# A change to a kernel

A Trainium2 kernel in Tile for eight cores. Each change is traced through the code before it is run; then its result is given, and at the end why.

## The inputs

From the reference program:

~~~python
kernel_name = 'mk_decoder_preln_d1_seqx_r2_07b9dd'
~~~

The reference program's inputs, by name, type and shape, before any split over the cores:

~~~text
x: bfloat16 [2, 2048, 512]
ctx_1024: bfloat16 [2, 154, 512]
L0_attn_w_qkv: bfloat16 [512, 1536]
L0_attn_proj_matrix: bfloat16 [16, 32, 128]
L0_attn_w_out: bfloat16 [512, 512]
L0_attn_b_out: bfloat16 [512]
L0_xattn_Wq: bfloat16 [512, 512]
L0_xattn_bq: bfloat16 [512]
L0_xattn_Wk: bfloat16 [512, 512]
L0_xattn_bk: bfloat16 [512]
L0_xattn_Wv: bfloat16 [512, 512]
L0_xattn_bv: bfloat16 [512]
L0_xattn_Wo: bfloat16 [512, 512]
L0_xattn_bo: bfloat16 [512]
L0_ffn_router_w: bfloat16 [512, 8]
L0_ffn_w_gate: bfloat16 [8, 512, 256]
L0_ffn_w_up: bfloat16 [8, 512, 256]
L0_ffn_w_down: bfloat16 [8, 256, 512]
L0_ffn_ws_gate: bfloat16 [512, 512]
L0_ffn_ws_up: bfloat16 [512, 512]
L0_ffn_ws_down: bfloat16 [512, 512]
~~~

## The kernel

This version passes the check below.

~~~python
from contextlib import ExitStack
import concourse.bass as bass
from concourse import mybir
F32 = mybir.dt.float32
BF16 = mybir.dt.bfloat16
AF = mybir.ActivationFunctionType
ALU = mybir.AluOpType
AX = mybir.AxisListType
GROUP = [list(range(8))]
T = 512
NT = 4
NH = 2
TH = T // NH
TPH = NT // NH
D = 512
KC = 4
H = 16
SK = 154
KP = 160
SCALE = 1.0 / (32.0 ** 0.5)
W4 = 15
B8 = 6
def input_shard_spec():
    return {
        "x": ("core_a", ("core_b", "hbm"), None),
        "ctx_1024": ("core_a", None, None),
    }
def kernel(tc, ins, outs):
    nc = tc.nc
    out = outs[0]
    pid_v = nc.vector.partition_id()
    with ExitStack() as st:
        wp = st.enter_context(tc.sbuf_pool(name="wp", bufs=1))
        sp = st.enter_context(tc.sbuf_pool(name="sp", bufs=1))
        tp = st.enter_context(tc.sbuf_pool(name="tp", bufs=2))
        pp = st.enter_context(tc.psum_pool(name="pp", bufs=4))
        def ps2(name="ps"):
            return pp.tile([128, 2, 512], F32, name=name, tag="ps", bufs=3)
        def pf(name="pf"):
            return pp.tile([128, 512], F32, name=name, tag="pf", bufs=2)
        def pfb(name="pfb"):
            return pp.tile([128, 8, 128], BF16, name=name, tag="pf", bufs=2)
        def w4(name):
            return wp.tile([128, 4, 512], BF16, name=name, tag="w4", bufs=W4)
        def b8(name, shape):
            return sp.tile([128] + shape, BF16, name=name, tag="b8", bufs=B8)
        nc.scalar.preload_act_table_set("natural_log_exp_and_others")
        x_sb = wp.tile([128, NT, D], BF16, name="x_sb")
        xv = ins["x"][0].rearrange("(t p) d -> p t d", p=128)
        for t in range(NT):
            nc.sync.dma_start(out=x_sb[:, t, :], in_=xv[:, t, :])
        w_k, w_v, w_q = w4("w_k"), w4("w_v"), w4("w_q")
        wv = ins["L0_attn_w_qkv"].rearrange("(c p) o -> p c o", p=128)
        nc.scalar.dma_start(out=w_k[:], in_=wv[:, :, 512:1024])
        def load_w(name, key, eng):
            t_ = w4(name)
            eng.dma_start(out=t_[:], in_=ins[key].rearrange("(c p) o -> p c o", p=128))
            return t_
        wk_n = load_w("wk_n", "L0_xattn_Wk", nc.scalar)
        eps5 = wp.tile([128, 1], F32, name="eps5")
        nc.vector.memset(eps5[:], 1e-5)
        eps8 = wp.tile([128, 1], F32, name="eps8")
        nc.vector.memset(eps8[:], 1e-8)
        identf = wp.tile([128, 128], F32, name="identf")
        ident = wp.tile([128, 128], BF16, name="ident")
        nc.gpsimd.memset(identf[:], 1.0)
        nc.gpsimd.affine_select(out=identf[:], in_=identf[:], pattern=[[-1, 128]], compare_op=ALU.is_equal,
                                fill=0.0, base=0, channel_multiplier=1)
        nc.vector.tensor_copy(ident[:], identf[:])
        bd = wp.tile([128, 4, 4, 128], BF16, name="bd")
        nc.gpsimd.memset(bd[:].rearrange("p g j f -> p (g j f)").bitcast(F32), 0.0)
        prc = wp.tile([128, 4, 128], BF16, name="prc")
        pv_ = ins["L0_attn_proj_matrix"].rearrange("(g j) d f -> j d g f", j=4)
        nc.sync.dma_start(out=w_v[:], in_=wv[:, :, 1024:1536])
        for j in range(4):
            nc.sync.dma_start(out=bd[32 * j:32 * j + 32, :, j, :], in_=pv_[j])
        nc.sync.dma_start(out=w_q[:], in_=wv[:, :, 0:512])
        for j in range(4):
            nc.sync.dma_start(out=prc[32 * j:32 * j + 32, :, :], in_=pv_[j])
        ctx_sb = wp.tile([128, 2, D], BF16, name="ctx_sb")
        nc.gpsimd.dma_start(out=ctx_sb[:, 0, :], in_=ins["ctx_1024"][0, 0:128, :])
        nc.gpsimd.dma_start(out=ctx_sb[0:26, 1, :], in_=ins["ctx_1024"][0, 128:154, :])
        wv_n = load_w("wv_n", "L0_xattn_Wv", nc.sync)
        wq_n = load_w("wq_n", "L0_xattn_Wq", nc.sync)
        wo_n = load_w("wo_n", "L0_xattn_Wo", nc.sync)
        wout = load_w("wout", "L0_attn_w_out", nc.sync)
        bq_r = wp.tile([128, 4], BF16, name="bq_r")
        bk_r = wp.tile([128, 4], BF16, name="bk_r")
        nc.gpsimd.dma_start(out=bq_r[:], in_=ins["L0_xattn_bq"].rearrange("(g p) -> p g", p=128))
        nc.gpsimd.dma_start(out=bk_r[:], in_=ins["L0_xattn_bk"].rearrange("(g p) -> p g", p=128))
        brow = wp.tile([1, 3, D], BF16, name="brow")
        for i, k in enumerate(("L0_xattn_bv", "L0_attn_b_out", "L0_xattn_bo")):
            nc.gpsimd.dma_start(out=brow[:, i, :], in_=ins[k][:].unsqueeze(0))
        rw = wp.tile([128, KC, 8], BF16, name="rw")
        nc.gpsimd.dma_start(out=rw[:], in_=ins["L0_ffn_router_w"].rearrange("(c p) e -> p c e", p=128))
        ones = wp.tile([128, 128], BF16, name="ones")
        nc.gpsimd.memset(ones[:], 1.0)
        onesT = wp.tile([128, 128], BF16, name="onesT")
        nc.gpsimd.memset(onesT[:], 0.0)
        for j in range(4):
            nc.gpsimd.memset(onesT[32 * j:32 * j + 26, 32 * j:32 * j + 32], 1.0)
        id4 = wp.tile([128, 4], BF16, name="id4")
        oneh = wp.tile([128, 4, 128], BF16, name="oneh")
        oneht = wp.tile([128, 4, 4, 32], BF16, name="oneht")
        nc.gpsimd.memset(oneht[:], 0.0)
        for j in range(4):
            nc.gpsimd.tensor_copy(id4[32 * j:32 * j + 32, :], identf[32 * j:32 * j + 32, 32 * j:32 * j + 4])
        nc.gpsimd.tensor_copy(oneh[:], id4[:].unsqueeze(2).to_broadcast([128, 4, 128]))
        for j in range(4):
            nc.gpsimd.tensor_copy(oneht[32 * j:32 * j + 32, :, j, 0:26],
                                  id4[32 * j:32 * j + 32, :].unsqueeze(2).to_broadcast([32, 4, 26]))
        nm_all = wp.tile([128, NT, 4, 32], BF16, name="nm_all")
        nc.gpsimd.memset(nm_all[:], 0.0)
        ctxT = wp.tile([128, KC, SK], BF16, name="ctxT")
        ctxR = wp.tile([128, KC, 4, 32], BF16, name="ctxR")
        nc.gpsimd.memset(ctxR[:], 0.0)
        ktl = wp.tile([128, 4, 4, 32], BF16, name="ktl")
        nc.gpsimd.memset(ktl[:], 0.0)
        vt = wp.tile([128, 4, 4, 32], BF16, name="vt")
        nc.gpsimd.memset(vt[:], 0.0)
        def ln_tile(src, t, dst, eng):
            s6 = tp.tile([128, 6], F32, name="s6", bufs=4)
            mv = tp.tile([128, 2], F32, name="mv", bufs=4)
            rs = tp.tile([128, 1], F32, name="rs", bufs=4)
            nc.vector.bn_stats(out=s6[:], in_=src[:, t, :])
            nc.vector.bn_aggr(out=mv[:], in_=s6[:])
            nc.scalar.activation(out=rs[:], in_=mv[:, 1:2], func=AF.Ln, bias=eps5[:])
            nc.scalar.activation(out=rs[:], in_=rs[:], func=AF.Exp, scale=-0.5)
            xh = tp.tile([128, D], BF16, name="xh")
            nc.vector.tensor_scalar(out=xh[:], in0=src[:, t, :], scalar1=mv[:, 0:1], scalar2=rs[:],
                                    op0=ALU.subtract, op1=ALU.mult)
            ps = pfb("psT")
            for c in range(KC):
                nc.tensor.transpose(out=ps[:, c, :], in_=xh[:, c * 128:(c + 1) * 128], identity=ident[:])
            if eng == 0:
                nc.scalar.copy(out=dst, in_=ps[:, 0:4, :])
            else:
                nc.vector.tensor_copy(dst, ps[:, 0:4, :])
        xT1 = w4("xT1")
        kT = w4("kT")
        for hf in range(2):
            cs = slice(hf * TH, (hf + 1) * TH)
            for i in range(2):
                t = 2 * hf + i
                ln_tile(x_sb, t, xT1[:, :, t * 128:(t + 1) * 128], 0)
            ps = ps2("ps_k")
            for g in range(4):
                for c in range(KC):
                    nc.tensor.matmul(ps[:, g // 2, (g % 2) * TH:(g % 2 + 1) * TH], w_k[:, c, g * 128:(g + 1) * 128], xT1[:, c, cs],
                                     start=c == 0, stop=c == KC - 1)
            for gp in range(2):
                o, i_ = kT[:, 2 * gp:2 * gp + 2, cs], ps[:, gp, :].rearrange("p (g t) -> p g t", g=2)
                if gp == 0:
                    nc.vector.tensor_copy(o, i_)
                else:
                    nc.scalar.copy(out=o, in_=i_)
        va = sp.tile([128, NT, H, 33], BF16, name="va")
        nc.gpsimd.memset(va[:, :, :, 32:33], 1.0)
        def elu1(dst, ps, on_act):
            a = tp.tile([128, 1056], F32, name="elu_a")[:, 0:1024]
            e = tp.tile([128, 1024], BF16, name="elu_e")
            pfl = ps[:].rearrange("p a b -> p (a b)")
            if on_act:
                nc.scalar.activation(out=a, in_=pfl, func=AF.Abs)
                nc.scalar.activation(out=e[:], in_=a, func=AF.Exp, scale=-1.0)
            else:
                nc.vector.tensor_scalar(out=a, in0=pfl, scalar1=0.0, scalar2=None, op0=ALU.min)
                nc.scalar.activation(out=e[:], in_=a, func=AF.Exp)
            nc.vector.scalar_tensor_tensor(out=dst, in0=pfl, scalar=1.0, in1=e[:], op0=ALU.add, op1=ALU.max)
        kf = [b8("kf%d" % i, [2, 4, 512]) for i in range(2)]
        for t in range(NT):
            for gp in range(2):
                ps = ps2("ps_kf")
                for i in range(2):
                    g = 2 * gp + i
                    nc.tensor.matmul(ps[:, i, :], kT[:, g, t * 128:(t + 1) * 128], bd[:, g].rearrange("p j f -> p (j f)"),
                                     start=True, stop=True)
                elu1(kf[t // 2][:, t % 2, 2 * gp:2 * gp + 2, :].rearrange("p a b -> p (a b)"), ps, gp == 0)
            ps = pf("ps_v")
            for c in range(KC):
                nc.tensor.matmul(ps[:], xT1[:, c, t * 128:(t + 1) * 128], w_v[:, c, :], start=c == 0, stop=c == KC - 1)
            nc.scalar.copy(out=va[:, t, :, 0:32], in_=ps[:].rearrange("p (h d) -> p h d", h=H))
        kvp = ps2("ps_kv")
        for h in range(H):
            o = kvp[:, h // 8, (h % 8) * 33:(h % 8) * 33 + 33]
            for t in range(NT):
                nc.tensor.matmul(o, kf[t // 2][:, t % 2, h // 4, (h % 4) * 128:(h % 4) * 128 + 128], va[:, t, h, :],
                                 start=t == 0, stop=t == NT - 1)
        kv_mine = sp.tile([128, 528], BF16, name="kv_mine")
        nc.vector.tensor_copy(kv_mine[:].rearrange("p (b c) -> p b c", b=2), kvp[:, :, 0:264])
        kv_all = b8("kv_all", [8, 528])
        with tc.collective(replica_groups=GROUP, shared_outs=[kv_all[:]], sems=1) as cc:
            (recv,) = cc.sems
            inc = cc.remote_dma_broadcast_einops(kv_all[:], kv_mine[:], remote_sem=recv, repeat="R p f -> S p R f")
            cc.wait_inc(recv, inc, acquire=[kv_all[:]])
        def idx(g, j):
            return g // 2 * 8 + j // 2 * 4 + j % 2 * 2 + g % 2
        def quad(fn, name):
            for gp in range(2):
                pair = [ps2(name), ps2(name)]
                for i in range(2):
                    for j in range(4):
                        fn(2 * gp + i, j, pair[j // 2][:, j % 2, i * TH:(i + 1) * TH])
                yield gp, pair
        qT = w4("qT")
        for gp in range(2):
            ps = ps2("ps_q")
            for i in range(2):
                g = 2 * gp + i
                for c in range(KC):
                    nc.tensor.matmul(ps[:, i, :], w_q[:, c, g * 128:(g + 1) * 128], xT1[:, c, :],
                                     start=c == 0, stop=c == KC - 1)
            nc.scalar.copy(out=qT[:, 2 * gp:2 * gp + 2, :], in_=ps[:])
        def qfeat(hf):
            qf = b8("qf%d" % hf, [H, TH])
            def mm(g, j, o):
                r = slice(32 * j, 32 * j + 32)
                nc.tensor.matmul(o, prc[r, g, :], qT[r, g, hf * TH:(hf + 1) * TH], start=True, stop=True, tile_position=(32 * j, 0))
            for gp, pair in quad(mm, "ps_qf"):
                for jp in range(2):
                    k = gp * 8 + jp * 4
                    elu1(qf[:, k:k + 4, :].rearrange("p a b -> p (a b)"), pair[jp], jp == 0)
            return qf
        qf0 = qfeat(0)
        def transpose_w(src, nm):
            wt = w4(nm)
            for cp in range(2):
                ps = pfb("psw")
                for c in range(2):
                    for o in range(4):
                        nc.tensor.transpose(out=ps[:, c * 4 + o, :], in_=src[:, o, (2 * cp + c) * 128:(2 * cp + c + 1) * 128], identity=ident[:])
                o_, i_ = wt[:, 2 * cp:2 * cp + 2, :], ps[:].rearrange("p (c o) f -> p c (o f)", c=2)
                if cp == 0:
                    nc.scalar.copy(out=o_, in_=i_)
                else:
                    nc.vector.tensor_copy(o_, i_)
            return wt
        ps = pfb("psctx")
        for c in range(KC):
            nc.tensor.transpose(out=ps[:, c, :], in_=ctx_sb[:, 0, c * 128:(c + 1) * 128], identity=ident[:])
            nc.tensor.transpose(out=ps[:, 4 + c, 0:26], in_=ctx_sb[0:26, 1, c * 128:(c + 1) * 128], identity=ident[0:26, 0:26])
        nc.scalar.copy(out=ctxT[:, :, 0:128], in_=ps[:, 0:4, :])
        nc.vector.tensor_copy(ctxT[:, :, 128:154], ps[:, 4:8, 0:26])
        for j in range(4):
            nc.gpsimd.tensor_copy(ctxR[:, :, j, 0:26], ctxT[:, :, 128:154])
        wkT = transpose_w(wk_n, "wkT")
        wvT = transpose_w(wv_n, "wvT")
        wqT = transpose_w(wq_n, "wqT")
        woT = transpose_w(wo_n, "woT")
        bq_f = wp.tile([128, 4], F32, name="bq_f")
        bk_f = wp.tile([128, 4], F32, name="bk_f")
        nc.gpsimd.tensor_copy(bq_f[:], bq_r[:])
        nc.gpsimd.tensor_copy(bk_f[:], bk_r[:])
        kx = wp.tile([128, 4, KP], BF16, name="kx")
        ps = ps2("ps_xk")
        for g in range(4):
            for c in range(KC):
                nc.tensor.matmul(ps[:, g // 2, (g % 2) * SK:(g % 2 + 1) * SK], wkT[:, c, g * 128:(g + 1) * 128], ctxT[:, c, :],
                                 start=c == 0, stop=c == KC - 1)
        for g in range(4):
            nc.scalar.activation(out=kx[:, g, 0:SK], in_=ps[:, g // 2, (g % 2) * SK:(g % 2 + 1) * SK], func=AF.Identity, bias=bk_f[:, g:g + 1])
        for j in range(4):
            nc.gpsimd.tensor_copy(ktl[32 * j:32 * j + 32, :, j, 0:26], kx[32 * j:32 * j + 32, :, 128:154])
        v_m = wp.tile([128, 512], BF16, name="v_m")
        ps = ps2("ps_xv")
        for c in range(KC):
            nc.tensor.matmul(ps[:, 0, :], ctxT[:, c, 0:128], wvT[:, c, :], start=c == 0, stop=False)
        nc.tensor.matmul(ps[:, 0, :], ones[0:1, :], brow[:, 0, :], start=False, stop=True)
        for c in range(KC):
            nc.tensor.matmul(ps[:, 1, :], ctxR[:, c].rearrange("p j i -> p (j i)"), wvT[:, c, :], start=c == 0, stop=False)
        nc.tensor.matmul(ps[:, 1, :], ones[0:1, :], brow[:, 0, :], start=False, stop=True)
        nc.scalar.copy(out=v_m[:], in_=ps[:, 0, :])
        for j in range(4):
            nc.vector.tensor_copy(vt[32 * j:32 * j + 26, :, j, :],
                                  ps[32 * j:32 * j + 26, 1, :].rearrange("p (g j d) -> p g j d", g=4, j=4)[:, :, j, :])
        gv = ins["L0_ffn_w_gate"].rearrange("e (c p) f -> p e c f", p=128)
        uv = ins["L0_ffn_w_up"].rearrange("e (c p) f -> p e c f", p=128)
        dv = ins["L0_ffn_w_down"].rearrange("(q e) (c p) d -> q p (e c) d", q=4, p=128)
        sg = load_w("sg", "L0_ffn_ws_gate", nc.sync)
        su = load_w("su", "L0_ffn_ws_up", nc.sync)
        wgu = []
        for e in range(8):
            w_ = wp.tile([128, 2, KC, 256], BF16, name="wgu%d" % e, tag="w4", bufs=W4)
            nc.sync.dma_start(out=w_[:, 0], in_=gv[:, e])
            nc.sync.dma_start(out=w_[:, 1], in_=uv[:, e])
            wgu.append(w_)
        sd = load_w("sd", "L0_ffn_ws_down", nc.sync)
        wd = []
        for q in range(4):
            w_ = w4("wd%d" % q)
            nc.sync.dma_start(out=w_[:], in_=dv[q])
            wd.append(w_)
        base = nc.vector.snap(pid_v & 4)
        s01 = tp.tile([128, 1056], F32, name="s01", tag="elu_a")[:].rearrange("p (a b) -> p a b", a=2)
        kv = sp.tile([128, H, 33], BF16, name="kv")
        nc.vector.tensor_tensor(out=s01, in0=kv_all[:, bass.ds(base, 2), :], in1=kv_all[:, bass.ds(base + 2, 2), :], op=ALU.add)
        nc.vector.tensor_tensor(out=kv[:].rearrange("p h c -> p (h c)"), in0=s01[:, 0, :], in1=s01[:, 1, :], op=ALU.add)
        ksb = sp.tile([128, H, 32], BF16, name="ksb")
        nc.vector.tensor_copy(ksb[:], kv[:, :, 32:33].to_broadcast([128, H, 32]))
        x1 = sp.tile([128, NT, D], F32, name="x1")
        def normalise(dst, ps, eps):
            dn = tp.tile([128, 512], F32, name="dn")
            if eps:
                nc.scalar.activation(out=dn[:], in_=ps[:, 1, :], func=AF.Ln, bias=eps8[:])
            else:
                nc.scalar.activation(out=dn[:], in_=ps[:, 1, :], func=AF.Ln)
            nc.scalar.activation(out=dn[:], in_=dn[:], func=AF.Exp, scale=-1.0)
            nc.vector.tensor_tensor(out=dst, in0=ps[:, 0, :], in1=dn[:], op=ALU.mult)
        def project(aT, i, w, row, dst, res):
            ps = pf("ps_o")
            nc.tensor.matmul(ps[:], ones[0:1, :], brow[:, row, :], start=True, stop=False)
            for g in range(4):
                nc.tensor.matmul(ps[:], aT[:, g, i * 128:(i + 1) * 128], w[:, g, :], start=False, stop=g == 3)
            nc.vector.tensor_tensor(out=dst, in0=ps[:], in1=res, op=ALU.add)
        HF = range(NH)
        S = [dict() for _ in HF]
        def st_attn(hf):
            aT = S[hf]["aT"] = sp.tile([128, 4, TH], BF16, name="aT", tag="aT", bufs=3)
            qf = S[hf]["qf"]
            for gp in range(2):
                ps = ps2("ps_at")
                for b in range(2):
                    for i in range(2):
                        for j in range(4):
                            g = 2 * gp + i
                            h = 4 * g + j
                            nc.tensor.matmul(ps[32 * j:32 * j + 32, b, i * TH:(i + 1) * TH], ksb[:, h, :] if b else kv[:, h, 0:32],
                                             qf[:, idx(g, j), :], start=True, stop=True, tile_position=(0, 32 * j))
                normalise(aT[:, 2 * gp:2 * gp + 2, :].rearrange("p a b -> p (a b)"), ps, True)
        def st_out1(hf):
            for i in range(TPH):
                t = hf * TPH + i
                project(S[hf]["aT"], i, wout, 1, x1[:, t, :], x_sb[:, t, :])
        def st_ln(hf):
            xT = S[hf]["xT"] = sp.tile([128, KC, TH], BF16, name="xTn", tag="xT", bufs=4)
            for i in range(TPH):
                ln_tile(x1, hf * TPH + i, xT[:, :, i * 128:(i + 1) * 128], i)
        def st_q2(hf):
            q2 = S[hf]["q2"] = sp.tile([128, 4, TH], BF16, name="q2", tag="q2", bufs=2)
            xT2 = S[hf]["xT"]
            for gp in range(2):
                ps = pf("ps_q2")
                for i in range(2):
                    g = 2 * gp + i
                    for c in range(KC):
                        nc.tensor.matmul(ps[:, i * TH:(i + 1) * TH], wqT[:, c, g * 128:(g + 1) * 128], xT2[:, c, :], start=c == 0, stop=c == KC - 1)
                if gp == 0:
                    nc.vector.tensor_tensor(out=q2[:, 0:2, :], in0=ps[:].rearrange("p (g t) -> p g t", g=2),
                                            in1=bq_f[:, 0:2].unsqueeze(2).to_broadcast([128, 2, TH]), op=ALU.add)
                else:
                    for i in range(2):
                        g = 2 * gp + i
                        nc.scalar.activation(out=q2[:, g, :], in_=ps[:, i * TH:(i + 1) * TH], func=AF.Identity, bias=bq_f[:, g:g + 1])
        def st_max(hf):
            nmT = S[hf]["nmT"] = sp.tile([128, TH], BF16, name="nmT", tag="nmT", bufs=2)
            q2 = S[hf]["q2"]
            for i in range(TPH):
                t = hf * TPH + i
                for gp in range(2):
                    pair = [ps2("ps_s"), ps2("ps_s")]
                    for k in range(2):
                        g = 2 * gp + k
                        for j in range(4):
                            r = slice(32 * j, 32 * j + 32)
                            nc.tensor.matmul(pair[j // 2][:, j % 2, k * SK:(k + 1) * SK], q2[r, g, i * 128:(i + 1) * 128], kx[r, g, 0:SK],
                                             start=True, stop=True, tile_position=(32 * j, 0))
                    for jp in range(2):
                        nc.vector.tensor_reduce(out=nm_all[:, t, 2 * jp:2 * jp + 2, 2 * gp:2 * gp + 2],
                                                in_=pair[jp][:, :, 0:308].rearrange("p i (h k) -> p i h k", h=2),
                                                axis=AX.X, op=ALU.max, negate=True)
                pt = pfb("ps_nm")
                nc.tensor.transpose(out=pt[:, 0, :], in_=nm_all[:, t].rearrange("p j r -> p (j r)"), identity=ident[:])
                nc.scalar.copy(out=nmT[:, i * 128:(i + 1) * 128], in_=pt[:, 0, :])
        def st_prob(hf):
            PT = S[hf]["PT"] = b8("PT%d" % hf, [H, TH])
            q2, nmT = S[hf]["q2"], S[hf]["nmT"]
            def mm(g, j, o):
                r = slice(32 * j, 32 * j + 32)
                nc.tensor.matmul(o, kx[r, g, 0:128], q2[r, g, :], start=True, stop=False, tile_position=(32 * j, 0))
                nc.tensor.matmul(o, oneh[r, g, :], nmT[r, :], start=False, stop=True, tile_position=(32 * j, 0))
            for gp, pair in quad(mm, "ps_st"):
                for jp in range(2):
                    k = gp * 8 + jp * 4
                    nc.scalar.activation(out=PT[:, k:k + 4, :].rearrange("p a b -> p (a b)"), in_=pair[jp][:].rearrange("p a b -> p (a b)"),
                                         func=AF.Exp, scale=SCALE)
            PTt = S[hf]["PTt"] = sp.tile([128, 4, TH], BF16, name="PTt", tag="PTt", bufs=2)
            ps = ps2("ps_stt")
            for g in range(4):
                o = ps[:, g // 2, (g % 2) * TH:(g % 2 + 1) * TH]
                nc.tensor.matmul(o, ktl[:, g].rearrange("p j i -> p (j i)"), q2[:, g, :], start=True, stop=False)
                nc.tensor.matmul(o, oneht[:, g].rearrange("k j i -> k (j i)"), nmT[:], start=False, stop=True)
            nc.scalar.activation(out=PTt[:].rearrange("p a b -> p (a b)"), in_=ps[:].rearrange("p a b -> p (a b)"), func=AF.Exp, scale=SCALE)
        def st_pv(hf):
            a2T = S[hf]["a2T"] = sp.tile([128, 4, TH], BF16, name="a2T", tag="aT", bufs=3)
            PT, PTt = S[hf]["PT"], S[hf]["PTt"]
            for gp in range(2):
                ps = ps2("ps_pv")
                for b in range(2):
                    for i in range(2):
                        g = 2 * gp + i
                        nc.tensor.matmul(ps[:, b, i * TH:(i + 1) * TH], onesT[:] if b else vt[:, g].rearrange("p j d -> p (j d)"),
                                         PTt[:, g, :], start=i == 0, stop=False, skip_group_check=True)
                for b in range(2):
                    for i in range(2):
                        for j in range(4):
                            g = 2 * gp + i
                            h = 4 * g + j
                            nc.tensor.matmul(ps[32 * j:32 * j + 32, b, i * TH:(i + 1) * TH], ones[:, 0:32] if b else v_m[:, h * 32:h * 32 + 32],
                                             PT[:, idx(g, j), :], start=False, stop=True, tile_position=(0, 32 * j), skip_group_check=True)
                normalise(a2T[:, 2 * gp:2 * gp + 2, :].rearrange("p a b -> p (a b)"), ps, False)
        def st_out2(hf):
            for i in range(TPH):
                t = hf * TPH + i
                project(S[hf]["a2T"], i, woT, 2, x1[:, t, :], x1[:, t, :])
        def st_router(hf):
            xT3 = S[hf]["xT"]
            wr = S[hf]["wr"] = sp.tile([128, TPH, 8], BF16, name="wr", tag="wr", bufs=2)
            for i in range(TPH):
                ps = pf("ps_r")
                for c in range(KC):
                    nc.tensor.matmul(ps[:, 0:8], xT3[:, c, i * 128:(i + 1) * 128], rw[:, c, :], start=c == 0, stop=c == KC - 1)
                m8 = tp.tile([128, 8], F32, name="m8")
                nmx = tp.tile([128, 1], F32, name="nmx")
                ex = tp.tile([128, 8], F32, name="ex")
                sm = tp.tile([128, 1], F32, name="sm")
                rc = tp.tile([128, 1], F32, name="rc")
                mk = tp.tile([128, 8], F32, name="mk")
                nc.vector.max(out=m8[:], in_=ps[:, 0:8])
                nc.vector.tensor_scalar(out=nmx[:], in0=m8[:, 0:1], scalar1=-1.0, scalar2=None, op0=ALU.mult)
                nc.scalar.activation(out=ex[:], in_=ps[:, 0:8], func=AF.Exp, bias=nmx[:], accum_out=sm[:])
                nc.vector.reciprocal(out=rc[:], in_=sm[:])
                nc.vector.tensor_scalar(out=mk[:], in0=ps[:, 0:8], scalar1=m8[:, 5:6], scalar2=rc[:], op0=ALU.is_ge, op1=ALU.mult)
                nc.vector.tensor_tensor(out=wr[:, i, :], in0=ex[:], in1=mk[:], op=ALU.mult)
        def st_wb(hf):
            wr = S[hf]["wr"]
            wb = S[hf]["wb"] = sp.tile([128, 8, TH], BF16, name="wb", tag="wb", bufs=2)
            for ep in range(2):
                ps = ps2("ps_wb")
                for i in range(4):
                    for t in range(TPH):
                        c0 = (i % 2) * TH + t * 128
                        nc.tensor.matmul(ps[:, i // 2, c0:c0 + 128], wr[:, t, 4 * ep + i:4 * ep + i + 1].to_broadcast([128, 128]),
                                         ident[:], start=True, stop=True)
                nc.scalar.copy(out=wb[:, 4 * ep:4 * ep + 4, :].rearrange("p a b -> p (a b)"), in_=ps[:].rearrange("p a b -> p (a b)"))
        NF = 20
        def lhs(ft, up):
            if ft < 4:
                w = su if up else sg
                return lambda c: w[:, c, ft * 128:(ft + 1) * 128]
            e, f = divmod(ft - 4, 2)
            return lambda c: wgu[e][:, up, c, f * 128:(f + 1) * 128]
        def up_mm(ps, ft, xT3):
            for b in range(2):
                lw = lhs(ft, b)
                for c in range(KC):
                    nc.tensor.matmul(ps[:, b * TH:(b + 1) * TH], lw(c), xT3[:, c, :], start=c == 0, stop=c == KC - 1)
        def up_glu(xT3, wb):
            hh = [b8("hh%d" % k, [NF // 2, TH]) for k in range(2)]
            for q in range(NF // 2):
                ps = ps2("ps_gu2")
                for f in range(2):
                    up_mm(ps[:, f, :], 2 * q + f, xT3)
                s = tp.tile([128, 2, TH], BF16, name="silu")
                nc.scalar.activation(out=s[:], in_=ps[:, :, 0:TH], func=AF.Silu)
                if q >= 2:
                    s2 = tp.tile([128, 2, TH], BF16, name="silu_w")
                    nc.gpsimd.tensor_tensor(out=s2[:], in0=s[:], in1=wb[:, q - 2:q - 1, :].to_broadcast([128, 2, TH]), op=ALU.mult)
                    s = s2
                nc.vector.tensor_tensor(out=hh[q // 5][:, 2 * (q % 5):2 * (q % 5) + 2, :], in0=ps[:, :, TH:2 * TH], in1=s[:], op=ALU.mult)
            return lambda ft, i: hh[ft // 10][:, ft % 10, i * 128:(i + 1) * 128]
        outv = out[:].flatten_outer_dims().rearrange("(r t p) d -> t p r d", r=8, t=NT)
        def down(hf, i, h, c0=0, c1=D):
            t = hf * TPH + i
            ps = pf("ps_y")
            for ft in range(NF):
                w = sd[:, ft, c0:c1] if ft < 4 else wd[(ft - 4) // 4][:, (ft - 4) % 4, c0:c1]
                nc.tensor.matmul(ps[:, 0:c1 - c0], h(ft, i), w, start=ft == 0, stop=ft == NF - 1)
            y = tp.tile([128, c1 - c0], BF16, name="y%d" % (c1 - c0), bufs=3 if c1 - c0 == D else 2)
            nc.vector.tensor_tensor(out=y[:], in0=ps[:, 0:c1 - c0], in1=x1[:, t, c0:c1], op=ALU.add)
            return t, c0, c1, y
        def send(ys):
            yall = [b8("yall%d_%d" % (t, c0), [8, c1 - c0]) for t, c0, c1, _ in ys]
            with tc.collective(replica_groups=GROUP, shared_outs=[a[:] for a in yall], sems=len(ys)) as cc:
                incs = [cc.remote_dma_broadcast_einops(a[:], y[3][:], remote_sem=s, repeat="R p f -> S p R f")
                        for a, y, s in zip(yall, ys, cc.sems)]
                for a, inc, s in zip(yall, incs, cc.sems):
                    cc.wait_inc(s, inc, acquire=[a[:]])
            for a, (t, c0, c1, y) in zip(yall, ys):
                nc.sync.dma_start(out=outv[t][:, :, c0:c1], in_=a[:])
        S[0]["qf"] = qf0
        st_attn(0)
        S[1]["qf"] = qfeat(1)
        st_attn(1)
        for stage in (st_out1, st_ln, st_q2, st_max, st_prob, st_pv, st_out2, st_ln, st_router, st_wb):
            for hf in HF:
                stage(hf)
        h0 = up_glu(S[0]["xT"], S[0]["wb"])
        h1 = up_glu(S[1]["xT"], S[1]["wb"])
        send([down(0, 0, h0), down(0, 1, h0)])
        send([down(1, 0, h1), down(1, 1, h1, 0, 256), down(1, 1, h1, 256, 512)])
~~~

## The check

Each version is built for the chip and then run in the instruction-level simulator with its race detector on. The run must end, and the outputs must be finite and agree with the reference within bounds. A version can fail by a data race, a semaphore race, a deadlock, NaN or inf, wrong values, a read of memory that it has not written, or a refusal by the build. The simulator fills memory that was never written with NaN and refuses most reads of bytes that still belong to an earlier tile. Tile gives a tile its slot at its first write; tiles of one tag take their slots in the order in which the code first writes them, while other ready work may be reordered; a deadlock over slots is found when the kernel is built.

## Change 1, to the kernel above

~~~diff
--- before.py
+++ after.py
@@ -19,16 +19,23 @@
 KP = 160
 SCALE = 1.0 / (32.0 ** 0.5)
 W4 = 15
-B8 = 6
+B8 = 4
 def input_shard_spec():
     return {
         "x": ("core_a", ("core_b", "hbm"), None),
         "ctx_1024": ("core_a", None, None),
+        "L0_xattn_Wk": (("core_b", "hbm"), None),
+        "L0_xattn_Wv": (("core_b", "hbm"), None),
+        "L0_xattn_bk": (("core_b", "hbm"),),
+        "L0_xattn_bv": (("core_b", "hbm"),),
+        "L0_xattn_Wq": (("core_a", "core_b", "hbm"), None),
+        "L0_xattn_Wo": (("core_a", "core_b", "hbm"), None),
     }
 def kernel(tc, ins, outs):
     nc = tc.nc
     out = outs[0]
     pid_v = nc.vector.partition_id()
+    pid_g = nc.gpsimd.partition_id()
     with ExitStack() as st:
         wp = st.enter_context(tc.sbuf_pool(name="wp", bufs=1))
         sp = st.enter_context(tc.sbuf_pool(name="sp", bufs=1))
@@ -48,48 +55,49 @@
         x_sb = wp.tile([128, NT, D], BF16, name="x_sb")
         xv = ins["x"][0].rearrange("(t p) d -> p t d", p=128)
         for t in range(NT):
-            nc.sync.dma_start(out=x_sb[:, t, :], in_=xv[:, t, :])
+            (nc.scalar if t % 2 else nc.sync).dma_start(out=x_sb[:, t, :], in_=xv[:, t, :])
         w_k, w_v, w_q = w4("w_k"), w4("w_v"), w4("w_q")
         wv = ins["L0_attn_w_qkv"].rearrange("(c p) o -> p c o", p=128)
-        nc.scalar.dma_start(out=w_k[:], in_=wv[:, :, 512:1024])
+        nc.sync.dma_start(out=w_k[:], in_=wv[:, :, 512:1024])
         def load_w(name, key, eng):
             t_ = w4(name)
             eng.dma_start(out=t_[:], in_=ins[key].rearrange("(c p) o -> p c o", p=128))
             return t_
-        wk_n = load_w("wk_n", "L0_xattn_Wk", nc.scalar)
         eps5 = wp.tile([128, 1], F32, name="eps5")
         nc.vector.memset(eps5[:], 1e-5)
         eps8 = wp.tile([128, 1], F32, name="eps8")
         nc.vector.memset(eps8[:], 1e-8)
-        identf = wp.tile([128, 128], F32, name="identf")
         ident = wp.tile([128, 128], BF16, name="ident")
-        nc.gpsimd.memset(identf[:], 1.0)
-        nc.gpsimd.affine_select(out=identf[:], in_=identf[:], pattern=[[-1, 128]], compare_op=ALU.is_equal,
+        nc.gpsimd.memset(ident[:], 1.0)
+        nc.gpsimd.affine_select(out=ident[:], in_=ident[:], pattern=[[-1, 128]], compare_op=ALU.is_equal,
                                 fill=0.0, base=0, channel_multiplier=1)
-        nc.vector.tensor_copy(ident[:], identf[:])
         bd = wp.tile([128, 4, 4, 128], BF16, name="bd")
         nc.gpsimd.memset(bd[:].rearrange("p g j f -> p (g j f)").bitcast(F32), 0.0)
         prc = wp.tile([128, 4, 128], BF16, name="prc")
         pv_ = ins["L0_attn_proj_matrix"].rearrange("(g j) d f -> j d g f", j=4)
+        for j in range(4):
+            nc.sync.dma_start(out=bd[32 * j:32 * j + 32, :, j, :], in_=pv_[j])
         nc.sync.dma_start(out=w_v[:], in_=wv[:, :, 1024:1536])
-        for j in range(4):
-            nc.sync.dma_start(out=bd[32 * j:32 * j + 32, :, j, :], in_=pv_[j])
+        ctx_sb = wp.tile([128, 2, D], BF16, name="ctx_sb")
+        wkv_n = wp.tile([128, 2, D], BF16, name="wkv_n")
+        wqo_n = wp.tile([64, 2, D], BF16, name="wqo_n")
         nc.sync.dma_start(out=w_q[:], in_=wv[:, :, 0:512])
         for j in range(4):
             nc.sync.dma_start(out=prc[32 * j:32 * j + 32, :, :], in_=pv_[j])
-        ctx_sb = wp.tile([128, 2, D], BF16, name="ctx_sb")
+        nc.sync.dma_start(out=wkv_n[:, 0, :], in_=ins["L0_xattn_Wk"][:, :])
+        nc.sync.dma_start(out=wkv_n[:, 1, :], in_=ins["L0_xattn_Wv"][:, :])
         nc.gpsimd.dma_start(out=ctx_sb[:, 0, :], in_=ins["ctx_1024"][0, 0:128, :])
         nc.gpsimd.dma_start(out=ctx_sb[0:26, 1, :], in_=ins["ctx_1024"][0, 128:154, :])
-        wv_n = load_w("wv_n", "L0_xattn_Wv", nc.sync)
-        wq_n = load_w("wq_n", "L0_xattn_Wq", nc.sync)
-        wo_n = load_w("wo_n", "L0_xattn_Wo", nc.sync)
+        nc.sync.dma_start(out=wqo_n[:, 0, :], in_=ins["L0_xattn_Wq"][:, :])
+        nc.sync.dma_start(out=wqo_n[:, 1, :], in_=ins["L0_xattn_Wo"][:, :])
         wout = load_w("wout", "L0_attn_w_out", nc.sync)
         bq_r = wp.tile([128, 4], BF16, name="bq_r")
-        bk_r = wp.tile([128, 4], BF16, name="bk_r")
+        bk_r = wp.tile([128, 1], BF16, name="bk_r")
         nc.gpsimd.dma_start(out=bq_r[:], in_=ins["L0_xattn_bq"].rearrange("(g p) -> p g", p=128))
-        nc.gpsimd.dma_start(out=bk_r[:], in_=ins["L0_xattn_bk"].rearrange("(g p) -> p g", p=128))
+        nc.gpsimd.dma_start(out=bk_r[:], in_=ins["L0_xattn_bk"][:].unsqueeze(1))
         brow = wp.tile([1, 3, D], BF16, name="brow")
-        for i, k in enumerate(("L0_xattn_bv", "L0_attn_b_out", "L0_xattn_bo")):
+        nc.gpsimd.dma_start(out=brow[:, 0, 0:128], in_=ins["L0_xattn_bv"][:].unsqueeze(0))
+        for i, k in ((1, "L0_attn_b_out"), (2, "L0_xattn_bo")):
             nc.gpsimd.dma_start(out=brow[:, i, :], in_=ins[k][:].unsqueeze(0))
         rw = wp.tile([128, KC, 8], BF16, name="rw")
         nc.gpsimd.dma_start(out=rw[:], in_=ins["L0_ffn_router_w"].rearrange("(c p) e -> p c e", p=128))
@@ -104,7 +112,7 @@
         oneht = wp.tile([128, 4, 4, 32], BF16, name="oneht")
         nc.gpsimd.memset(oneht[:], 0.0)
         for j in range(4):
-            nc.gpsimd.tensor_copy(id4[32 * j:32 * j + 32, :], identf[32 * j:32 * j + 32, 32 * j:32 * j + 4])
+            nc.gpsimd.tensor_copy(id4[32 * j:32 * j + 32, :], ident[32 * j:32 * j + 32, 32 * j:32 * j + 4])
         nc.gpsimd.tensor_copy(oneh[:], id4[:].unsqueeze(2).to_broadcast([128, 4, 128]))
         for j in range(4):
             nc.gpsimd.tensor_copy(oneht[32 * j:32 * j + 32, :, j, 0:26],
@@ -116,8 +124,9 @@
         nc.gpsimd.memset(ctxR[:], 0.0)
         ktl = wp.tile([128, 4, 4, 32], BF16, name="ktl")
         nc.gpsimd.memset(ktl[:], 0.0)
-        vt = wp.tile([128, 4, 4, 32], BF16, name="vt")
-        nc.gpsimd.memset(vt[:], 0.0)
+        PK, PV, PT_, PQ, PO, PN = 0, 154, 282, 410, 666, 922
+        pay = wp.tile([128, PN], BF16, name="pay")
+        nc.gpsimd.memset(pay[:, PT_:PQ], 0.0)
         def ln_tile(src, t, dst, eng):
             s6 = tp.tile([128, 6], F32, name="s6", bufs=4)
             mv = tp.tile([128, 2], F32, name="mv", bufs=4)
@@ -157,7 +166,7 @@
         va = sp.tile([128, NT, H, 33], BF16, name="va")
         nc.gpsimd.memset(va[:, :, :, 32:33], 1.0)
         def elu1(dst, ps, on_act):
-            a = tp.tile([128, 1056], F32, name="elu_a")[:, 0:1024]
+            a = tp.tile([128, 1024], BF16, name="elu_a")[:]
             e = tp.tile([128, 1024], BF16, name="elu_e")
             pfl = ps[:].rearrange("p a b -> p (a b)")
             if on_act:
@@ -222,19 +231,6 @@
                     elu1(qf[:, k:k + 4, :].rearrange("p a b -> p (a b)"), pair[jp], jp == 0)
             return qf
         qf0 = qfeat(0)
-        def transpose_w(src, nm):
-            wt = w4(nm)
-            for cp in range(2):
-                ps = pfb("psw")
-                for c in range(2):
-                    for o in range(4):
-                        nc.tensor.transpose(out=ps[:, c * 4 + o, :], in_=src[:, o, (2 * cp + c) * 128:(2 * cp + c + 1) * 128], identity=ident[:])
-                o_, i_ = wt[:, 2 * cp:2 * cp + 2, :], ps[:].rearrange("p (c o) f -> p c (o f)", c=2)
-                if cp == 0:
-                    nc.scalar.copy(out=o_, in_=i_)
-                else:
-                    nc.vector.tensor_copy(o_, i_)
-            return wt
         ps = pfb("psctx")
         for c in range(KC):
             nc.tensor.transpose(out=ps[:, c, :], in_=ctx_sb[:, 0, c * 128:(c + 1) * 128], identity=ident[:])
@@ -243,36 +239,51 @@
         nc.vector.tensor_copy(ctxT[:, :, 128:154], ps[:, 4:8, 0:26])
         for j in range(4):
             nc.gpsimd.tensor_copy(ctxR[:, :, j, 0:26], ctxT[:, :, 128:154])
-        wkT = transpose_w(wk_n, "wkT")
-        wvT = transpose_w(wv_n, "wvT")
-        wqT = transpose_w(wq_n, "wqT")
-        woT = transpose_w(wo_n, "woT")
+        wkvT = wp.tile([128, 2, KC, 128], BF16, name="wkvT")
+        ps = pfb("psw")
+        for b in range(2):
+            for c in range(KC):
+                nc.tensor.transpose(out=ps[:, 4 * b + c, :], in_=wkv_n[:, b, c * 128:(c + 1) * 128], identity=ident[:])
+        nc.vector.tensor_copy(wkvT[:].rearrange("p b c f -> p (b c f)"), ps[:].rearrange("p b f -> p (b f)"))
+        ps = pfb("psw")
+        for b in range(2):
+            for c in range(KC):
+                nc.tensor.transpose(out=ps[:, 4 * b + c, 0:64], in_=wqo_n[:, b, c * 128:(c + 1) * 128], identity=ident[0:64, 0:64])
+        nc.vector.tensor_copy(pay[:, PQ:PN].rearrange("p (b f) -> p b f", f=64), ps[:, :, 0:64])
         bq_f = wp.tile([128, 4], F32, name="bq_f")
-        bk_f = wp.tile([128, 4], F32, name="bk_f")
+        bk_f = wp.tile([128, 1], F32, name="bk_f")
         nc.gpsimd.tensor_copy(bq_f[:], bq_r[:])
         nc.gpsimd.tensor_copy(bk_f[:], bk_r[:])
-        kx = wp.tile([128, 4, KP], BF16, name="kx")
-        ps = ps2("ps_xk")
-        for g in range(4):
-            for c in range(KC):
-                nc.tensor.matmul(ps[:, g // 2, (g % 2) * SK:(g % 2 + 1) * SK], wkT[:, c, g * 128:(g + 1) * 128], ctxT[:, c, :],
-                                 start=c == 0, stop=c == KC - 1)
-        for g in range(4):
-            nc.scalar.activation(out=kx[:, g, 0:SK], in_=ps[:, g // 2, (g % 2) * SK:(g % 2 + 1) * SK], func=AF.Identity, bias=bk_f[:, g:g + 1])
+        ps = pf("ps_xk")
+        for c in range(KC):
+            nc.tensor.matmul(ps[:, 0:SK], wkvT[:, 0, c, :], ctxT[:, c, :], start=c == 0, stop=c == KC - 1)
+        nc.scalar.activation(out=pay[:, PK:PK + SK], in_=ps[:, 0:SK], func=AF.Identity, bias=bk_f[:])
+        ps = pf("ps_xv")
+        for c in range(KC):
+            nc.tensor.matmul(ps[:, 0:128], ctxT[:, c, 0:128], wkvT[:, 1, c, :], start=c == 0, stop=False)
+        nc.tensor.matmul(ps[:, 0:128], ones[0:1, :], brow[:, 0, 0:128], start=False, stop=True)
+        for c in range(KC):
+            nc.tensor.matmul(ps[:, 128:256], ctxR[:, c].rearrange("p j i -> p (j i)"), wkvT[:, 1, c, :], start=c == 0, stop=False)
+        nc.tensor.matmul(ps[:, 128:256], ones[0:1, :], brow[:, 0, 0:128], start=False, stop=True)
+        nc.scalar.copy(out=pay[:, PV:PV + 128], in_=ps[:, 0:128])
+        for j in range(4):
+            nc.vector.tensor_copy(pay[32 * j:32 * j + 26, PT_ + 32 * j:PT_ + 32 * j + 32], ps[32 * j:32 * j + 26, 128 + 32 * j:160 + 32 * j])
+        pay_all = sp.tile([128, 8, PN], BF16, name="pay_all", tag="big", bufs=1)
+        with tc.collective(replica_groups=GROUP, shared_outs=[pay_all[:]], sems=1) as cc:
+            (recv,) = cc.sems
+            inc = cc.remote_dma_broadcast_einops(pay_all[:], pay[:], remote_sem=recv, repeat="R p f -> S p R f")
+            cc.wait_inc(recv, inc, acquire=[pay_all[:]])
+        base_g = nc.gpsimd.snap(pid_g & 4)
+        kx = wp.tile([128, 4, SK], BF16, name="kx")
+        vv = wp.tile([128, 4, 256], BF16, name="vv")
+        wqT = w4("wqT")
+        nc.gpsimd.tensor_copy(kx[:], pay_all[:, bass.ds(base_g, 4), PK:PK + SK])
         for j in range(4):
             nc.gpsimd.tensor_copy(ktl[32 * j:32 * j + 32, :, j, 0:26], kx[32 * j:32 * j + 32, :, 128:154])
-        v_m = wp.tile([128, 512], BF16, name="v_m")
-        ps = ps2("ps_xv")
+        nc.gpsimd.tensor_copy(vv[:], pay_all[:, bass.ds(base_g, 4), PV:PV + 256])
         for c in range(KC):
-            nc.tensor.matmul(ps[:, 0, :], ctxT[:, c, 0:128], wvT[:, c, :], start=c == 0, stop=False)
-        nc.tensor.matmul(ps[:, 0, :], ones[0:1, :], brow[:, 0, :], start=False, stop=True)
-        for c in range(KC):
-            nc.tensor.matmul(ps[:, 1, :], ctxR[:, c].rearrange("p j i -> p (j i)"), wvT[:, c, :], start=c == 0, stop=False)
-        nc.tensor.matmul(ps[:, 1, :], ones[0:1, :], brow[:, 0, :], start=False, stop=True)
-        nc.scalar.copy(out=v_m[:], in_=ps[:, 0, :])
-        for j in range(4):
-            nc.vector.tensor_copy(vt[32 * j:32 * j + 26, :, j, :],
-                                  ps[32 * j:32 * j + 26, 1, :].rearrange("p (g j d) -> p g j d", g=4, j=4)[:, :, j, :])
+            nc.gpsimd.tensor_copy(wqT[:, c, :].rearrange("p (r o) -> p r o", r=8), pay_all[:, :, PQ + 64 * c:PQ + 64 * c + 64])
+        woT = [pay_all[:, :, PO + 64 * c:PO + 64 * c + 64] for c in range(KC)]
         gv = ins["L0_ffn_w_gate"].rearrange("e (c p) f -> p e c f", p=128)
         uv = ins["L0_ffn_w_up"].rearrange("e (c p) f -> p e c f", p=128)
         dv = ins["L0_ffn_w_down"].rearrange("(q e) (c p) d -> q p (e c) d", q=4, p=128)
@@ -291,13 +302,13 @@
             nc.sync.dma_start(out=w_[:], in_=dv[q])
             wd.append(w_)
         base = nc.vector.snap(pid_v & 4)
-        s01 = tp.tile([128, 1056], F32, name="s01", tag="elu_a")[:].rearrange("p (a b) -> p a b", a=2)
+        x1 = sp.tile([128, NT, D], F32, name="x1")
+        s01 = x1[:].rearrange("p a b -> p (a b)")[:, 0:1056].rearrange("p (a b) -> p a b", a=2)
         kv = sp.tile([128, H, 33], BF16, name="kv")
         nc.vector.tensor_tensor(out=s01, in0=kv_all[:, bass.ds(base, 2), :], in1=kv_all[:, bass.ds(base + 2, 2), :], op=ALU.add)
         nc.vector.tensor_tensor(out=kv[:].rearrange("p h c -> p (h c)"), in0=s01[:, 0, :], in1=s01[:, 1, :], op=ALU.add)
         ksb = sp.tile([128, H, 32], BF16, name="ksb")
         nc.vector.tensor_copy(ksb[:], kv[:, :, 32:33].to_broadcast([128, H, 32]))
-        x1 = sp.tile([128, NT, D], F32, name="x1")
         def normalise(dst, ps, eps):
             dn = tp.tile([128, 512], F32, name="dn")
             if eps:
@@ -310,7 +321,7 @@
             ps = pf("ps_o")
             nc.tensor.matmul(ps[:], ones[0:1, :], brow[:, row, :], start=True, stop=False)
             for g in range(4):
-                nc.tensor.matmul(ps[:], aT[:, g, i * 128:(i + 1) * 128], w[:, g, :], start=False, stop=g == 3)
+                nc.tensor.matmul(ps[:], aT[:, g, i * 128:(i + 1) * 128], w(g), start=False, stop=g == 3)
             nc.vector.tensor_tensor(out=dst, in0=ps[:], in1=res, op=ALU.add)
         HF = range(NH)
         S = [dict() for _ in HF]
@@ -330,9 +341,9 @@
         def st_out1(hf):
             for i in range(TPH):
                 t = hf * TPH + i
-                project(S[hf]["aT"], i, wout, 1, x1[:, t, :], x_sb[:, t, :])
+                project(S[hf]["aT"], i, lambda g: wout[:, g, :], 1, x1[:, t, :], x_sb[:, t, :])
         def st_ln(hf):
-            xT = S[hf]["xT"] = sp.tile([128, KC, TH], BF16, name="xTn", tag="xT", bufs=4)
+            xT = S[hf]["xT"] = sp.tile([128, KC, TH], BF16, name="xTn", tag="xT", bufs=3)
             for i in range(TPH):
                 ln_tile(x1, hf * TPH + i, xT[:, :, i * 128:(i + 1) * 128], i)
         def st_q2(hf):
@@ -398,20 +409,20 @@
                 for b in range(2):
                     for i in range(2):
                         g = 2 * gp + i
-                        nc.tensor.matmul(ps[:, b, i * TH:(i + 1) * TH], onesT[:] if b else vt[:, g].rearrange("p j d -> p (j d)"),
+                        nc.tensor.matmul(ps[:, b, i * TH:(i + 1) * TH], onesT[:] if b else vv[:, g, 128:256],
                                          PTt[:, g, :], start=i == 0, stop=False, skip_group_check=True)
                 for b in range(2):
                     for i in range(2):
                         for j in range(4):
                             g = 2 * gp + i
                             h = 4 * g + j
-                            nc.tensor.matmul(ps[32 * j:32 * j + 32, b, i * TH:(i + 1) * TH], ones[:, 0:32] if b else v_m[:, h * 32:h * 32 + 32],
+                            nc.tensor.matmul(ps[32 * j:32 * j + 32, b, i * TH:(i + 1) * TH], ones[:, 0:32] if b else vv[:, g, 32 * j:32 * j + 32],
                                              PT[:, idx(g, j), :], start=False, stop=True, tile_position=(0, 32 * j), skip_group_check=True)
                 normalise(a2T[:, 2 * gp:2 * gp + 2, :].rearrange("p a b -> p (a b)"), ps, False)
         def st_out2(hf):
             for i in range(TPH):
                 t = hf * TPH + i
-                project(S[hf]["a2T"], i, woT, 2, x1[:, t, :], x1[:, t, :])
+                project(S[hf]["a2T"], i, lambda g: woT[g], 2, x1[:, t, :], x1[:, t, :])
         def st_router(hf):
             xT3 = S[hf]["xT"]
             wr = S[hf]["wr"] = sp.tile([128, TPH, 8], BF16, name="wr", tag="wr", bufs=2)
@@ -454,8 +465,13 @@
                 lw = lhs(ft, b)
                 for c in range(KC):
                     nc.tensor.matmul(ps[:, b * TH:(b + 1) * TH], lw(c), xT3[:, c, :], start=c == 0, stop=c == KC - 1)
-        def up_glu(xT3, wb):
-            hh = [b8("hh%d" % k, [NF // 2, TH]) for k in range(2)]
+        def up_glu(hf):
+            xT3, wb = S[hf]['xT'], S[hf]['wb']
+            if hf == 0:
+                big = sp.tile([128, NF, TH], BF16, name="hh0", tag="big", bufs=1)
+                hh = [big[:, 0:NF // 2], big[:, NF // 2:NF]]
+            else:
+                hh = [b8("hh%d" % k, [NF // 2, TH]) for k in range(2)]
             for q in range(NF // 2):
                 ps = ps2("ps_gu2")
                 for f in range(2):
@@ -494,7 +510,7 @@
         for stage in (st_out1, st_ln, st_q2, st_max, st_prob, st_pv, st_out2, st_ln, st_router, st_wb):
             for hf in HF:
                 stage(hf)
-        h0 = up_glu(S[0]["xT"], S[0]["wb"])
-        h1 = up_glu(S[1]["xT"], S[1]["wb"])
+        h0 = up_glu(0)
         send([down(0, 0, h0), down(0, 1, h0)])
+        h1 = up_glu(1)
         send([down(1, 0, h1), down(1, 1, h1, 0, 256), down(1, 1, h1, 256, 512)])
~~~

### Trace

1. The hunks, in order.
   - `B8` goes from 6 to 4. Six inputs gain shard specs, and `pid_g` is added.
   - Loads: the `x` loads alternate queues. `wk_n`..`wo_n` become `wkv_n` [128,2,512] and `wqo_n` [64,2,512]. `ident` is built in place in BF16. `bk_r` is [128,1]. Only `brow[:, 0, 0:128]` is filled in row 0.
   - `id4` reads `ident`. `vt` goes. `pay` [128,922] comes, with columns 282:410 zeroed.
   - `elu_a` becomes BF16.
   - `transpose_w` goes, replaced by two `psw` banks.
   - K and V are computed for one 128-feature group into `pay` and broadcast into `pay_all` (tag "big", bufs=1). GpSimd unpacks it into `kx`, `vv`, `wqT`. `woT` becomes views of `pay_all`.
   - `s01` moves into `x1`. `project` takes a callable. Tag `xT` drops to 3 slots. `st_pv` reads `vv`.
   - `hh0` of half 0 takes tag "big". The first `send` precedes `up_glu(1)`.

2. Shards. Does rank order match the slices? `x` is split as core_a, then (core_b, hbm). The output view `(r t p)` with `R` stores rank r's rows at r, so r = 4·core_a + 2·core_b + hbm. `Wk` and `Wv` split four ways give 128 rows, group r&3. `Wq` and `Wo` split eight ways give 64 rows, block r. `pid_g & 4` is 0 or 4, the first rank of the same batch. `bass.ds(base_g, 4)` ends at 8 at most. Ranks 4..7 hold groups 0..3 of batch 1's context, which is what batch 1 needs. Order agrees.

3. K arithmetic. The old `wkT[p, c, row]` was Wk[row, 128c+p]. The new `wkvT[:, 0, c, :]` holds the same for the core's 128 rows, from `wkv_n[:, b, c*128:(c+1)*128]` transposed. The product with `ctxT` puts feature g·128+p on partition p, 154 columns, plus `bk_f[:]`, the core's own 128 biases. `kx[:, g, :]` then equals the old layout. `KP` padding was never read, as the readers use 0:SK and 128:154.

4. V arithmetic. `pay[:, 154:282]` takes 128 context rows by the group's 128 features. The tail uses rows 32j..32j+25 and PSUM columns 128+32j..160+32j. It lands at 282+32j, on zeros from the memset, so it is the block diagonal that `vt[:, g]` was. `vv` copies 154:410, so `vv[:, g, 128:256]` is the tail and `vv[:, g, 32j:32j+32]` is head 4g+j. The bias uses `brow[:, 0, 0:128]`, exactly the filled part. Columns 128:512 of row 0 are unwritten, but `project` reads only rows 1 and 2. Closed.

5. Do the two groups in one `ps_xv` bank spoil each other? The second group's `start` clears the bank's has_written bits, and by the Trainium skill's page "PSUM — Partial Sum Buffer" the clear touches bits, not data. The first group is already complete and is not added to again. Columns are disjoint, and both copies come after. No loss.

6. Query and output weights. The second `psw` holds slot 4b+c, 64 columns each, from `wqo_n[:, b, ...]` with `ident[0:64, 0:64]`. The copy packs to `PQ + 64*(4b+c)`: Wq at 410+64c, Wo at 666+64c, end 922. `wqT[:, c, 64r+o]` takes `pay_all[:, r, 410+64c+o]`, correct. All of `pay` is covered: 0:154, 154:282, 282:410 by memset, 410:922. The broadcast reads no unwritten byte, and the unused half of each PSUM slot is never copied.

7. Legality of `woT[g]`. It is a moving operand [128, 8, 64] with step 922, 512 columns, into a 512-column bank. Dim 0 is the partitions and later dims are element steps, which is what the SBUF page requires. The output is 2-D with the same count. Whether the builder compares shapes rather than counts is not visible; counts agree. GpSimd operands are all in SBUF, and the PSUM copies are on Vector or Scalar. PSUM bf16 reads are element-aligned.

8. GpSimd order. Can one core start unpacking early, or `ktl` read `kx` written by another core? The copies wait on the collective's `acquire=[pay_all[:]]`. `ktl[32j..]` reads the partitions it writes, and Tile tracks the tiles anyway. `ident` is memset then selected in place on the same partitions, and `id4` reads the same quadrant's rows.

9. Tag b8, four slots, in first-write order: kf0, kf1, kv_all, qf0, qf1, PT0, PT1, yall0_0, yall1_0, hh0, hh1 (half 1), yall2_0, yall3_0, yall3_256. The first four fill it.
   - qf1 needs a kf, last read by `kvp`, which precedes.
   - PT0 takes the other kf. PT1 takes kv_all (dead after `s01`) or qf0.
   - The first two yalls take what remains of kv_all, qf0, qf1, all dead after `st_attn`.
   - hh0 and hh1 take PT0 and PT1, dead after `st_pv`.
   - yall2_0 and yall3_0 take the first yalls after the output DMA. yall3_256 needs an hh slot; the last `down` call is evaluated before `send`, and its `y` tiles are separate.

   No write waits on a later reader of itself. The moved first `send` is what makes this work: its tiles come before half 1's hh.

10. Tag "big", one slot. `hh0` overwrites `pay_all`, whose last readers are the `st_out2` matmuls via `woT`, for both halves. `up_glu(0)` follows every stage, so the release can happen; none of those matmuls needs hh0. The views `big[:, 0:10]` and `big[:, 10:20]` are indexed q//5 and ft//10, matching.

11. Tag xT, three slots, four tiles: the fourth is `st_ln(1)` second pass, needing half 0's first xT, last read in `st_q2(0)`. Released well before.

12. Tag w4, 15 slots. The order is w_k, w_v, w_q, wout, xT1, kT, qT, wqT, sg, su, wgu0-4, making 15. Eight more follow: wgu5-7, sd, wd0-3. Eight early tiles free up: w_k, w_v, w_q, xT1, kT, qT by `qfeat(1)`, wout by `st_out1(1)`, wqT by `st_q2(1)`. All are freed before `up_glu(0)` needs the weights. Exactly enough, with no cycle.

13. `s01` in `x1`: 1056 of 2048 fp32 per partition, written, then read for `kv`. `st_out1` writes `x1` later and depends on `kv` through `aT`. No clash.

14. Space. Change per partition: b8 −16896, identf −512, vt −1024, v_m −1024, elu_a −4352, xT −2048, kx −48; wkv_n +2048, wqo_n +2048, pay +1844, wkvT +2048, vv +2048, pay_all +14752. The sum is −1116 B, so the total does not grow beyond padding.

15. Accuracy. BF16 `elu_a` changes the exponent by at most 2^-9 relative before `Exp`, whose result is BF16 already. For x > 0 the max still picks x+1. The effect is about that of existing rounding. BF16 K, V and weights are as before.

16. Collectives. Both early collectives and the two sends are issued in one order on every core, with own semaphores from `cc.sems` and `acquire` on the destination. `pay` is not reused, so the outgoing reads have no later writer. The row length of 1844 bytes is not a multiple of 32; the Trainium skill gives a 32-byte rule for transposes only.

17. No fault follows. The riskiest access is `hh0` over `pay_all` while `woT` views still read it; `big = sp.tile([128, NF, TH], BF16, name="hh0", tag="big", bufs=1)` closes it, since the shared single slot waits for those readers. The remaining doubt is the builder's view of the 3-D moving operand. The forecast is a pass.

Verdict before the run: it passes the check (chance of passing: 83 in 100).

### Result

The version passed the check.

## Why change 1 passed

A near version deadlocked:

~~~text
concourse.bass_interp.DeadlockException: Deadlock detected!
Tile wqT_631 (needed by I-638, InstTensorCopy from kernel.py::310) is waiting for a slot of tag 'w4' of pool 'wp' (bufs=15); all of that tag's slots are held by sd_613, sg_585, su_587, wd0_615, wd1_617, wd2_619, wd3_621, wgu0_589, wgu1_592, wgu2_595, wgu3_598, wgu4_601, wgu5_604, wgu6_607, wgu7_610.
If the tiles on a line above must be live at the same time, raise bufs= for their tag or give some of them another tag.
Core 0, ins I-861, InstMatmult from kernel.py::357 deadlocked waiting for instruction I-638, InstTensorCopy from kernel.py::310 to complete in instruction I-861
[cut]
~~~

From that version to this one (the hunks that bear on the fault; one other is left out):

~~~diff
--- before.py
+++ after.py
@@ -274,4 +274,15 @@
             inc = cc.remote_dma_broadcast_einops(pay_all[:], pay[:], remote_sem=recv, repeat="R p f -> S p R f")
             cc.wait_inc(recv, inc, acquire=[pay_all[:]])
+        base_g = nc.gpsimd.snap(pid_g & 4)
+        kx = wp.tile([128, 4, SK], BF16, name="kx")
+        vv = wp.tile([128, 4, 256], BF16, name="vv")
+        wqT = w4("wqT")
+        nc.gpsimd.tensor_copy(kx[:], pay_all[:, bass.ds(base_g, 4), PK:PK + SK])
+        for j in range(4):
+            nc.gpsimd.tensor_copy(ktl[32 * j:32 * j + 32, :, j, 0:26], kx[32 * j:32 * j + 32, :, 128:154])
+        nc.gpsimd.tensor_copy(vv[:], pay_all[:, bass.ds(base_g, 4), PV:PV + 256])
+        for c in range(KC):
+            nc.gpsimd.tensor_copy(wqT[:, c, :].rearrange("p (r o) -> p r o", r=8), pay_all[:, :, PQ + 64 * c:PQ + 64 * c + 64])
+        woT = [pay_all[:, :, PO + 64 * c:PO + 64 * c + 64] for c in range(KC)]
         gv = ins["L0_ffn_w_gate"].rearrange("e (c p) f -> p e c f", p=128)
         uv = ins["L0_ffn_w_up"].rearrange("e (c p) f -> p e c f", p=128)
@@ -300,14 +310,4 @@
         ksb = sp.tile([128, H, 32], BF16, name="ksb")
         nc.vector.tensor_copy(ksb[:], kv[:, :, 32:33].to_broadcast([128, H, 32]))
-        kx = wp.tile([128, 4, SK], BF16, name="kx")
-        vv = wp.tile([128, 4, 256], BF16, name="vv")
-        wqT = w4("wqT")
-        nc.gpsimd.tensor_copy(kx[:], pay_all[:, bass.ds(base_g, 4), PK:PK + SK])
-        for j in range(4):
-            nc.gpsimd.tensor_copy(ktl[32 * j:32 * j + 32, :, j, 0:26], kx[32 * j:32 * j + 32, :, 128:154])
-        nc.gpsimd.tensor_copy(vv[:], pay_all[:, bass.ds(base_g, 4), PV:PV + 256])
-        for c in range(KC):
-            nc.gpsimd.tensor_copy(wqT[:, c, :].rearrange("p (r o) -> p r o", r=8), pay_all[:, :, PQ + 64 * c:PQ + 64 * c + 64])
-        woT = [pay_all[:, :, PO + 64 * c:PO + 64 * c + 64] for c in range(KC)]
         def normalise(dst, ps, eps):
             dn = tp.tile([128, 512], F32, name="dn")
~~~

The easiest place to break was the `w4` tag with `W4 = 15`. Two rules decide it: the check text says that tiles of one tag are first written in code order, and tiles of one tag share its `bufs` slots.

In this version the copies into `wqT` stand before `sg = load_w("sg", ...)`. The first writes run `w_k`, `w_v`, `w_q`, `wout`, `xT1`, `kT`, `qT`, `wqT`, then `sg`, `su`, `wgu0` to `wgu4`, which makes 15. The other eight (`wgu5` to `wgu7`, `sd`, `wd0` to `wd3`) take the slots of the eight early tiles. None of those tiles needs an FFN weight before its last read.

The near version wrote `wqT` after the loop `for q in range(4):`. Seven early tiles came first, then 2 + 8 + 1 + 4 = 15 FFN tiles. The message names exactly those 15 as holders and `wqT_631`, which I-638 needs, as waiting for a slot. They are freed only after reads in `up_glu` and `down`, which depend on `st_q2` and so on `wqT`. The blocked I-861 is a matmul that waits for that copy, and only the `st_q2` matmuls read `wqT`. Moving the `nc.gpsimd.tensor_copy(wqT...)` block ahead of the loads removes the cycle.

On a chip. No chip run of this version is shown, and a pass in the simulator leaves that open.

The trace in hindsight. Step 12 decided it, with a count that holds: 8 early tiles, 15 FFN tiles, 15 slots. Step 17 named another access, `pay_all` under `hh0`, as riskiest.

Step 9, "The moved first `send` is what makes this work", is false by hand count. With `up_glu(1)` first, its `hh0` and `hh1` would take two dead b8 slots and the first yalls those of `PT0` and `PT1` (not run).

Step 14's "The sum is −1116 B" omits `bk_r` (−6) and `bk_f` (−12); it is −1134 unpadded.

Step 15's bound of 2^-9 is too small: BF16 keeps eight significant bits, so rounding `elu_a` changes it by up to 2^-8 relative.

Step 8's "reads the partitions it writes" closes nothing: cores count from the start partition, so for `j` above 0 another core wrote them. Tile's semaphores order it.

The pass settles that the build accepts the `woT` operand of step 7.

To carry over. When a tile in a tag with few slots is filled later or earlier than before, count that tag's first writes in code order and check that every slot it must wait for can be freed without it.
